# A change to a kernel

A Trainium2 kernel in Tile. Each change is traced through the code before it is run; then its result is given, and at the end why.

## The inputs

From the reference program:

~~~python
kernel_name = 'mk_gnn_preln_d1_gnn_r8_06bf6d'
_drawn_inputs = setup_inputs
def setup_inputs(seed: int=0):
    np.random.seed(seed)
    _w = jnp.asarray
    def _rec_inputs():
        import jax
        import jax.numpy as jnp
        _gk = jax.random.key(seed)
        x = -0.0003713 + 1 * jax.random.normal(jax.random.fold_in(_gk, 1), (12500, 256), jnp.float32)
        _s = jax.random.randint(jax.random.fold_in(_gk, 2), (100000,), 0, 12500, jnp.int32)
        _d = jax.random.randint(jax.random.fold_in(_gk, 3), (100000,), 0, 12500, jnp.int32)
        _loop = jnp.arange(12500, dtype=jnp.int32)
        src = jnp.concatenate([_s, _d, _loop])
        dst = jnp.concatenate([_d, _s, _loop])
        _o = jnp.argsort(dst, stable=True)
        src = src[_o]
        dst = dst[_o]
        edge_type_8 = jax.random.randint(jax.random.fold_in(_gk, 12), (212500,), 0, 8, jnp.int32)
        return (x, src, dst, edge_type_8)
    x, src, dst, edge_type_8 = _rec_inputs()
    def _L0_gnn_setup():
        import jax, jax.numpy as jnp
        import numpy as np
        N_NODES = 6250
        N_EDGES = 100000
        IN_FEAT = 256
        OUT_FEAT = 256
        NUM_RELS = 8
        ALPHA = 0.5
        key = jax.random.key(seed)
        k1, k2, k3, k4, k5, k6 = jax.random.split(key, 6)
        x = jax.random.normal(k1, (N_NODES, IN_FEAT), dtype=jnp.float32)
        edge_index = jax.random.randint(k2, (2, N_EDGES), 0, N_NODES, dtype=jnp.int64)
        edge_type = jax.random.randint(k3, (N_EDGES,), 0, NUM_RELS, dtype=jnp.int64)
        gain = float(np.sqrt(2.0))
        lim_w = gain * float(np.sqrt(6.0 / (IN_FEAT + OUT_FEAT)))
        weight = jax.random.uniform(k4, (NUM_RELS, IN_FEAT, OUT_FEAT), dtype=jnp.float32, minval=-lim_w, maxval=lim_w)
        loop_weight = jax.random.uniform(k5, (IN_FEAT, OUT_FEAT), dtype=jnp.float32, minval=-lim_w, maxval=lim_w)
        h_bias = jnp.zeros((OUT_FEAT,), dtype=jnp.float32)
        return {'edge_index': edge_index, 'x': x, 'edge_type': edge_type, 'weight': weight, 'h_bias': h_bias, 'loop_weight': loop_weight}
    _L0_gnn_all = _L0_gnn_setup()
    _L0_gnn_in = {k: v for k, v in _L0_gnn_all.items() if k in ('weight', 'h_bias', 'loop_weight')}
    del _L0_gnn_all
    return {'x': x, 'src': src, 'dst': dst, 'edge_type_8': edge_type_8, 'L0_gnn_weight': _L0_gnn_in['weight'], 'L0_gnn_h_bias': _L0_gnn_in['h_bias'], 'L0_gnn_loop_weight': _L0_gnn_in['loop_weight']}
def setup_inputs(seed=0):
    import zlib
    import numpy as np
    out = dict(_drawn_inputs(seed))
    spreads = {'L0_gnn_h_bias': (0.0, 0.31)}
    factors = {}
    for name, (base, spread) in spreads.items():
        noise = np.random.default_rng([zlib.crc32(name.encode()), seed]).standard_normal(out[name].shape)
        drawn = base * np.exp(spread * noise) if base else spread * noise
        out[name] = jnp.asarray(drawn.astype(out[name].dtype))
    for name, factor in factors.items():
        out[name] = (out[name] * factor).astype(out[name].dtype)
    return out
~~~

## The kernel

This version passes the check below.

~~~python
import dataclasses
from contextlib import ExitStack
import concourse.bass as bass
import concourse.tile as tile
from concourse import mybir
from concourse.masks import make_identity, make_lower_triangular
from concourse._compat import with_exitstack
F32 = mybir.dt.float32
BF16 = mybir.dt.bfloat16
I32 = mybir.dt.int32
AF = mybir.ActivationFunctionType
ALU = mybir.AluOpType
AX = mybir.AxisListType
PSUM = bass.MemoryType.PSUM
DRAM = bass.MemoryType.DRAM
SYNC_DEP = mybir.DependencyInfo(mybir.DependencyClass.Sync, mybir.DependencyReason.DATA)
DVE = mybir.EngineType.DVE
P = 128
EPS = 1e-5
ALPHA = 0.5
XG = 4
WIN = 16
GROUP = 128
SLOTS = 6
CLEARED = 3
RING = GROUP * SLOTS
MSGS = 41
AHEAD = 38
QUAD = 4
PAIR = 2
BATCH = 4
ROWS = 6
FIRST = 4
SPLIT = 5
LATE = 8
PREP = 30
REGS = 16
class Plan:
    def __init__(self, N, E):
        self.NT = NT = -(-E // P)
        slack = 6.5 * (E / 4) ** 0.5 / P + 1.0
        self.rate = rate = E / (N * P)
        self.low = [(1 / rate, -slack / rate), (1.1 / rate, -(2.0 + 0.1 * E / P) / rate)]
        self.high = [(1 / rate, slack / rate)]
        self.starts = list(range(0, N, GROUP))
        self.ends = self.starts[1:] + [N]
        self.NG = NG = len(self.starts)
        self.last = [
            min([NT - 1, *(int((e + 2 - b) / a) + 1 for a, b in self.low)]) for e in self.ends]
        self.last = [min(NT - 1, t + (PAIR - 1 - t) % PAIR) for t in self.last]
        self.last[-1] = NT - 1
        a, b = self.high[0]
        self.first = [max(0, int((s - WIN - 2 - b) / a) - 1) if s else 0 for s in self.starts]
def general_path(tc, x, src, dst, etype, bias, out, h32, w, wl, ident):
    nc = tc.nc
    N, D = x.shape
    E = src.shape[0]
    KC = D // P
    R = w.shape[2] // D
    with tc.tile_pool(name="gd", bufs=1, space=DRAM) as gd, \
            tc.tile_pool(name="gc", bufs=1) as gc, \
            tc.tile_pool(name="gs", bufs=1) as gs, \
            tc.tile_pool(name="gp", bufs=1, space=PSUM) as gp:
        hx = gd.tile([N * R, D], F32, name="hx")
        acc = gd.tile([N + P, D], F32, name="gacc")
        before = gc.tile([P, P], F32, name="before")
        make_lower_triangular(nc, before, val=1.0, diag=False)
        spare = gc.tile([P, 1], F32, name="spare")
        nc.gpsimd.iota(spare, pattern=[[0, 1]], base=N, channel_multiplier=1,
                       allow_small_or_imprecise_dtypes=True)
        bias_bc = gc.tile([P, D], F32, name="bias_bc")
        nc.sync.dma_start(
            bias_bc, bass.AP(tensor=bias.tensor, offset=bias.offset, ap=[[0, P], [1, D]]))
        def at(a, start, n):
            return a[start : start + n] if isinstance(start, int) else a[bass.ds(start, n)]
        def nodes(d0, n):
            hr = gs.tile([P, D], F32, name="g_hr")
            nc.sync.dma_start(hr[:n], at(h32, d0, n))
            xr = gs.tile([P, D], F32, name="g_xr")
            nc.sync.dma_start(xr[:n], at(x, d0, n))
            pt = gp.tile([P, KC, P], F32, name="g_pt")
            for c in range(KC):
                nc.tensor.transpose(pt[:, c, :n], hr[:n, c * P : (c + 1) * P], ident[:n, :n])
            ht = gs.tile([P, KC, P], F32, name="g_ht")
            nc.vector.tensor_copy(ht[:, :, :n], pt[:, :, :n])
            ph = gp.tile([P, D], F32, name="g_ph")
            for c in range(KC):
                nc.tensor.matmul(ph[:n], ht[:, c, :n], wl[:, c, :], start=(c == 0), stop=(c == KC - 1))
            nc.vector.tensor_add(xr[:n], xr[:n], ph[:n])
            nc.vector.tensor_add(xr[:n], xr[:n], bias_bc[:n])
            nc.sync.dma_start(at(acc, d0, n), xr[:n])
            hs = gs.tile([P, R, D], F32, name="g_hs")
            for r in range(R):
                pr = gp.tile([P, D], F32, name="g_pr")
                for c in range(KC):
                    nc.tensor.matmul(
                        pr[:n], ht[:, c, :n], w[:, c, r * D : (r + 1) * D],
                        start=(c == 0), stop=(c == KC - 1))
                nc.vector.tensor_copy(hs[:n, r, :], pr[:n])
            nc.sync.dma_start(
                at(hx.rearrange("(n r) d -> n r d", r=R), d0, n), hs[:n])
        def edges(e0, n):
            column = [[1, n], [1, 1]]
            c = {}
            for name, a in (("s", src), ("d", dst), ("t", etype)):
                i = gs.tile([P, 1], I32, name=f"g_{name}")
                nc.sync.dma_start(i[:n], at(a, e0, n).rearrange("(p q) -> p q", q=1))
                c[name] = gs.tile([P, 1], F32, name=f"g_{name}f")
                nc.vector.tensor_copy(c[name][:n], i[:n])
            row = gs.tile([P, P], I32, name="g_row")
            nc.sync.dma_start(row[:n, :n], at(dst, e0, n).unsqueeze(0).to_broadcast([n, n]))
            same = gs.tile([P, P], F32, name="g_same")
            nc.vector.tensor_copy(same[:n, :n], row[:n, :n])
            nc.vector.tensor_scalar(same[:n, :n], same[:n, :n], c["d"][:n], None, op0=ALU.is_equal)
            earlier = gs.tile([P, P], F32, name="g_earlier")
            nc.vector.tensor_mul(earlier[:n, :n], same[:n, :n], before[:n, :n])
            moved = gs.tile([P, 1], F32, name="g_moved")
            nc.vector.tensor_reduce(moved[:n], earlier[:n, :n], AX.X, ALU.max)
            away = gs.tile([P, 1], F32, name="g_away")
            nc.vector.tensor_sub(away[:n], spare[:n], c["d"][:n])
            nc.vector.tensor_mul(away[:n], away[:n], moved[:n])
            to = gs.tile([P, 1], I32, name="g_to")
            nc.vector.tensor_add(to[:n], away[:n], c["d"][:n])
            of = gs.tile([P, 1], I32, name="g_of")
            nc.vector.scalar_tensor_tensor(
                of[:n], c["s"][:n], float(R), c["t"][:n], op0=ALU.mult, op1=ALU.add)
            m = gs.tile([P, D], F32, name="g_m")
            nc.gpsimd.indirect_dma_start(
                out=m[:n], out_offset=None, in_=hx[:, :],
                in_offset=bass.IndirectOffsetOnAxis(ap=of[:n, 0:1], axis=0))
            ps = gp.tile([P, D], F32, name="g_ps")
            nc.tensor.matmul(ps[:n], same[:n, :n], m[:n], start=True, stop=True)
            ss = gs.tile([P, D], F32, name="g_ss")
            nc.vector.tensor_copy(ss[:n], ps[:n])
            nc.gpsimd.indirect_dma_start(
                out=acc[:, :], out_offset=bass.IndirectOffsetOnAxis(ap=to[:n, 0:1], axis=0),
                in_=ss[:n], in_offset=None, compute_op=ALU.add)
        for body, total in ((nodes, N), (edges, E)):
            if total // P:
                with tc.For_i(0, total // P * P, P) as i:
                    body(i, P)
            if total % P:
                body(total // P * P, total % P)
        nc.sync.dma_start(out, acc[:N])
@with_exitstack
def kernel_body(
    ctx: ExitStack,
    tc: tile.TileContext,
    x: bass.AP,
    src: bass.AP,
    dst: bass.AP,
    etype: bass.AP,
    weight: bass.AP,
    bias: bass.AP,
    loop_weight: bass.AP,
    out: bass.AP,
):
    nc = tc.nc
    N, D = x.shape
    E = src.shape[0]
    R = weight.shape[0]
    KC = D // P
    C = R * WIN
    assert C <= P and KC * C <= 512
    plan = Plan(N, E)
    NJ = N // P
    NM = NJ * P
    NR = N - NM
    NT = plan.NT
    NTF = E // P
    EL = E - (NT - 1) * P
    NB = -(-NT // P)
    scale = ALPHA**0.5
    loop_scale = (1.0 - ALPHA) ** 0.5
    dram = ctx.enter_context(tc.tile_pool(name="dram", bufs=1, space=DRAM))
    h32 = dram.tile([N, D], F32, name="h32")
    htab = dram.tile([N, 3 * D], BF16, name="htab")
    const = ctx.enter_context(tc.tile_pool(name="const", bufs=1))
    ident = const.tile([P, P], F32, name="ident")
    iota_i = const.tile([P, C], I32, name="iota_i")
    iota_f = const.tile([P, C], F32, name="iota_f")
    eps = const.tile([P, 1], F32, name="eps")
    ones = const.tile([P, 1], F32, name="ones")
    zero = const.tile([P, 1], F32, name="zero")
    bias_bc = const.tile([P, D], F32, name="bias_bc")
    w = const.tile([P, KC, R * D], F32, name="w")
    wl = const.tile([P, KC, D], F32, name="wl")
    gidx = const.tile([P, NB * P], I32, name="gidx")
    col = const.tile([P, NB * P], F32, name="col")
    low = const.tile([P, NB], F32, name="low")
    high = const.tile([P, NB], F32, name="high")
    counts = const.tile([P, NB], F32, name="counts")
    flag = const.tile([1, 1], I32, name="flag")
    NK = -(-N // RING)
    wraps = const.tile([P, NK], F32, name="wraps")
    def edges(t):
        return P if t < NTF else EL
    with ExitStack() as main:
        ring = main.enter_context(tc.tile_pool(name="ringp", bufs=1))
        acc = ring.tile([P, KC, R, RING + 2 * WIN], F32, name="acc")
        ep = main.enter_context(tc.tile_pool(name="ep", bufs=2))
        rowp = main.enter_context(tc.tile_pool(name="rowp", bufs=ROWS))
        splitp = main.enter_context(tc.tile_pool(name="splitp", bufs=2))
        small = main.enter_context(tc.tile_pool(name="small", bufs=4))
        msgs = main.enter_context(tc.tile_pool(name="msgs", bufs=MSGS))
        ohs = main.enter_context(tc.tile_pool(name="ohs", bufs=3))
        dense = main.enter_context(tc.tile_pool(name="dense", bufs=2))
        rows = main.enter_context(tc.tile_pool(name="rows", bufs=3))
        ps_e = main.enter_context(tc.tile_pool(name="ps_e", bufs=5, space=PSUM))
        ps_d = main.enter_context(tc.tile_pool(name="ps_d", bufs=1, space=PSUM))
        ps_o = main.enter_context(tc.tile_pool(name="ps_o", bufs=2, space=PSUM))
        msg, oh, offsets, kind = {}, {}, {}, {}
        added, zeroed = {}, {}
        state = {"h32": None, "htab": None}
        def load_indices(b):
            nat = {}
            for name, a, pad in (("s", src, 0), ("d", dst, -1), ("t", etype, 0)):
                n = ep.tile([P, P], I32, name=f"nat_{name}")
                full = min(P, NTF - b * P)
                if full < P:
                    nc.vector.memset(n, pad)
                e0 = b * P * P
                if full:
                    nc.sync.dma_start(
                        n[:full, :], a[e0 : e0 + full * P].rearrange("(p q) -> p q", q=P))
                if full < P and NTF < NT:
                    nc.sync.dma_start(
                        n[full : full + 1, :EL], a[NTF * P : E].rearrange("(p q) -> p q", p=1))
                nat[name] = n
            return nat
        def put(b, cols, dtype_f, to):
            pt = ps_d.tile([P, D], F32, tag="pt", name="ptr")
            nc.tensor.transpose(pt[:, :P], cols, ident)
            nc.vector.tensor_copy(to[:, b * P : (b + 1) * P], pt[:, :P])
        def sources(b, nat):
            sf = ep.tile([P, P], F32, name="sf")
            nc.vector.tensor_copy(sf, nat["s"])
            put(b, sf, I32, gidx)
        def columns(b, nat):
            base = small.tile([P, 1], F32, name="base")
            nc.vector.tensor_scalar(
                base, nat["d"][:, 0:1], low[:, b : b + 1], high[:, b : b + 1], op0=ALU.max, op1=ALU.min)
            rel = ep.tile([P, P], F32, name="rel")
            nc.vector.tensor_scalar(rel, nat["d"], base, None, op0=ALU.subtract)
            ok = ep.tile([P, P], F32, name="ok")
            nc.vector.tensor_scalar(ok, rel, 0.0, None, op0=ALU.is_ge)
            nc.vector.scalar_tensor_tensor(ok, rel, float(WIN), ok, op0=ALU.is_lt, op1=ALU.mult)
            nc.vector.scalar_tensor_tensor(rel, nat["t"], float(WIN), rel, op0=ALU.mult, op1=ALU.add)
            nc.vector.scalar_tensor_tensor(rel, rel, 1.0, ok, op0=ALU.add, op1=ALU.mult)
            nc.vector.tensor_reduce(counts[:, b : b + 1], ok, AX.X, ALU.add)
            put(b, rel, F32, col)
            return base
        def places(b, base):
            wrapped = small.tile([P, NK], F32, name="wrapped")
            nc.vector.tensor_scalar(wrapped, wraps, base, None, op0=ALU.is_lt)
            turns = small.tile([P, 1], F32, name="turns")
            nc.vector.tensor_reduce(turns, wrapped, AX.X, ALU.add)
            pos = small.tile([P, 1], F32, name="pos")
            nc.vector.scalar_tensor_tensor(pos, turns, float(-RING), base, op0=ALU.mult, op1=ALU.add)
            pt = ps_d.tile([P, D], F32, tag="pt", name="ptr")
            nc.tensor.transpose(pt[0:1, :P], pos, ident)
            offs = small.tile([1, P], I32, name="offs")
            nc.vector.tensor_copy(offs, pt[0:1, :P])
            return offs
        def verdict():
            count = small.tile([P, 1], F32, name="count")
            nc.vector.tensor_reduce(count, counts, AX.X, ALU.add)
            pc = ps_d.tile([P, D], F32, tag="pt", name="ptr")
            nc.tensor.matmul(pc[0:1, 0:1], count, ones, start=True, stop=True)
            nc.vector.tensor_scalar(flag, pc[0:1, 0:1], float(E), None, op0=ALU.not_equal)
            state["general"] = nc.values_load(flag[0:1, 0:1], min_val=0, max_val=1)
        place = {}
        def prepare(b):
            got = {}
            return [
                lambda: got.update(load_indices(b)),
                lambda: sources(b, got),
                lambda: got.update(base=columns(b, got)),
                lambda: place.update({b: places(b, got["base"])}),
            ] + [verdict] * (b == NB - 1)
        x_main = x[:NM].rearrange("(p j) d -> p j d", p=P)
        h_main = h32[:NM].rearrange("(p j) d -> p j d", p=P)
        t_main = htab[:NM].rearrange("(p j) d -> p j d", p=P)
        groups = [(j, min(XG, NJ - j), P) for j in range(0, NJ, XG)]
        if NR:
            groups.insert(1, (NJ, 1, NR))
        def moments(rows_, n, k, name):
            stats = small.tile([P, BATCH, 6], F32, name=f"{name}stats")
            mv = small.tile([P, BATCH, 2], F32, name=f"{name}mv")
            for j in range(k):
                nc.vector.bn_stats(stats[:n, j, :], rows_[j])
            for j in range(k):
                nc.vector.bn_aggr(mv[:n, j, :], stats[:n, j, :])
            rstd = small.tile([P, BATCH], F32, name=f"{name}rstd")
            nc.scalar.activation(rstd[:n, :k], mv[:n, :k, 1], AF.Sqrt, bias=eps[:n], scale=1.0)
            shift = small.tile([P, BATCH], F32, name=f"{name}shift")
            def after():
                nc.vector.reciprocal(rstd[:n, :k], rstd[:n, :k])
                nc.vector.scalar_tensor_tensor(
                    shift[:n, :k], mv[:n, :k, 0], -1.0, rstd[:n, :k], op0=ALU.mult, op1=ALU.mult)
                for j in range(k):
                    nc.scalar.activation(
                        rows_[j], rows_[j], AF.Relu, bias=shift[:n, j : j + 1], scale=rstd[:n, j : j + 1])
            return after
        xts = {}
        def load_rows(i):
            if i < len(groups):
                j0, nj, n = groups[i]
                xts[i] = rowp.tile([P, XG, D], F32, name="xt")
                if n == P:
                    nc.sync.dma_start(xts[i][:, :nj, :], x_main[:, j0 : j0 + nj, :])
                else:
                    nc.sync.dma_start(xts[i][:n, 0, :], x[NM:])
        def norm_rows(i):
            j0, nj, n = groups[i]
            xt = xts.pop(i)
            after = moments([xt[:n, j, :] for j in range(nj)], n, nj, "n_")
            def rest():
                after()
                if n == P:
                    nc.sync.dma_start(h_main[:, j0 : j0 + nj, :], xt[:, :nj, :])
                else:
                    nc.sync.dma_start(h32[NM:], xt[:n, 0, :])
                load_rows(i + ROWS - 2)
            return rest
        def load_split(i):
            if i < len(groups):
                j0, nj, n = groups[i]
                xts[i] = rowp.tile([P, XG, D], F32, name="xt")
                if n == P:
                    nc.sync.dma_start(xts[i][:, :nj, :], h_main[:, j0 : j0 + nj, :])
                else:
                    nc.sync.dma_start(xts[i][:n, 0, :], h32[NM:])
        def split_rows(i):
            j0, nj, n = groups[i]
            got = {}
            def parts(k):
                return got["ht"][:n, :nj, k * D : (k + 1) * D]
            def first():
                load_split(i + 2)
                got["xt"] = xts.pop(i)
                got["h"] = got["xt"][:n, :nj, :]
                got["ht"] = splitp.tile([P, XG, 3 * D], BF16, name="ht")
                nc.scalar.activation(parts(0), got["h"], AF.Copy)
            def second():
                nc.vector.tensor_sub(got["h"], got["h"], parts(0))
                nc.scalar.activation(parts(1), got["h"], AF.Copy)
            def third():
                nc.vector.tensor_sub(parts(2), got["h"], parts(1))
            def fourth():
                if n == P:
                    nc.sync.dma_start(t_main[:, j0 : j0 + nj, :], got["ht"][:, :nj, :])
                else:
                    nc.sync.dma_start(htab[NM:], got["ht"][:n, 0, :])
            return [first, second, third, fourth]
        def gather(t):
            n = edges(t)
            if t % QUAD:
                kind[t] = kind[t - 1]
            elif state["htab"] is not None and t >= state["htab"] + LATE:
                kind[t] = "split"
            elif state["h32"] is not None and t >= state["h32"] + LATE:
                kind[t] = "h"
            else:
                kind[t] = "x"
            table = {"split": htab, "h": h32, "x": x}[kind[t]]
            if kind[t] == "split":
                msg[t] = msgs.tile([P, 3 * D], BF16, tag="msg", name="msg")
            else:
                msg[t] = msgs.tile([P, D], F32, tag="msg", name="msg")
            nc.gpsimd.indirect_dma_start(
                out=msg[t][:n], out_offset=None, in_=table[:, :],
                in_offset=bass.IndirectOffsetOnAxis(ap=gidx[:n, t : t + 1], axis=0))
        def onehots(t):
            n = min(QUAD, NT - t)
            which = BF16 if kind[t] == "split" else F32
            o = ohs.tile([P, QUAD, C], which, tag="oh", name="oh")
            nc.vector.tensor_tensor(
                o[:, :n, :], iota_f.unsqueeze(1).to_broadcast([P, n, C]),
                col[:, t : t + n].unsqueeze(2).to_broadcast([P, n, C]), op=ALU.is_equal)
            for i in range(n):
                oh[t + i] = o[:, i, :]
        def load_offsets(t0):
            n = min(REGS, NT - t0)
            b, q = divmod(t0, P)
            _, vals = nc.values_load_multi_w_load_instructions(
                place[b][0:1, q : q + n], engines=[DVE], min_val=0, max_val=RING - 1,
                skip_runtime_bounds_check_because="clamped to the ring where it is computed")
            for i, v in enumerate(vals):
                offsets[t0 + i] = v
        def edge_sums(t):
            n = edges(t)
            m, o = msg.pop(t), oh.pop(t)
            K = 3 if kind[t] == "split" else 1
            if t % PAIR == 0:
                sums["ps"] = ps_e.tile([P, PAIR, KC, R, WIN], F32, name="ps")
            ps = sums["ps"][:, t % PAIR]
            for c in range(KC):
                for k in range(K):
                    nc.tensor.matmul(
                        ps[:, c].rearrange("p r d -> p (r d)"),
                        m[:n, k * D + c * P : k * D + (c + 1) * P], o[:n],
                        start=(k == 0), stop=(k == K - 1))
            return ps
        sums = {}
        order = RING + WIN
        def add_sums(t, ps):
            a = acc[:, :, :, bass.ds(offsets.pop(t), WIN)]
            a = dataclasses.replace(a, dep_tracking_offset=order)
            i = nc.vector.tensor_tensor(a, a, ps, op=ALU.add)
            added[t] = i.ins
            for g in range(1, plan.NG):
                if plan.first[g] == t:
                    assert not plan.first[g] or (g, "slot") in zeroed
                    for k in [k for k in zeroed if k[0] == g or k[1] == "wrap"]:
                        tc.add_manual_dep(
                            i.ins, zeroed.pop(k).name, SYNC_DEP, reason="columns are empty")
        def clear(g):
            s0 = plan.starts[g] % RING
            a = acc[:, :, :, s0 : s0 + GROUP].rearrange("p c r d -> p (c r) d")
            i = nc.scalar.activation(a, zero.unsqueeze(2).to_broadcast([P, KC * R, GROUP]), AF.Copy)
            zeroed[g, "slot"] = i.ins
        got = {}
        def group_ahead(g):
            d0, n = plan.starts[g], plan.ends[g] - plan.starts[g]
            def begin():
                got["h", g] = rows.tile([P, D], F32, name="hr")
                nc.sync.dma_start(got["h", g][:n], h32[d0 : d0 + n])
                got["x", g] = rows.tile([P, D], F32, name="xr")
                nc.sync.dma_start(got["x", g][:n], x[d0 : d0 + n])
            def own():
                pst = ps_d.tile([P, KC, P], F32, tag="pt", name="pst")
                for c in range(KC):
                    nc.tensor.transpose(
                        pst[:, c, :n], got["h", g][:n, c * P : (c + 1) * P], ident[:n, :n])
                got["self", g] = dense.tile([P, KC, GROUP], F32, name="self_t")
                nc.scalar.activation(got["self", g][:, :, :n], pst[:, :, :n], AF.Copy)
                xr = got["x", g]
                nc.vector.tensor_add(xr[:n], xr[:n], bias_bc[:n])
            return [(0.0, begin), (0.4, own)]
        def group_work(g):
            d0, n = plan.starts[g], plan.ends[g] - plan.starts[g]
            s0 = d0 % RING
            first_dep = [True]
            def wrap():
                i = nc.vector.tensor_add(
                    acc[:, :, :, 0:WIN], acc[:, :, :, 0:WIN], acc[:, :, :, RING : RING + WIN])
                tc.add_manual_dep(i.ins, added[plan.last[g]].name, SYNC_DEP, reason="sums complete")
                i = nc.vector.memset(acc[:, :, :, RING : RING + WIN], 0.0)
                zeroed[g, "wrap"] = i.ins
            def product(r, c):
                if (r, c) == (R, 0):
                    got["out", g] = ps_o.tile([P, D], F32, name="po")
                if r == R:
                    lhs, rhs = got["self", g][:, c, :n], wl[:, c, :]
                else:
                    lhs, rhs = acc[:, c, r, s0 : s0 + n], w[:, c, r * D : (r + 1) * D]
                i = nc.tensor.matmul(got["out", g][:n], lhs, rhs, start=(r == R and c == 0),
                                     stop=(r == R - 1 and c == KC - 1))
                if r < R and first_dep[0]:
                    first_dep[0] = False
                    tc.add_manual_dep(i.ins, added[plan.last[g]].name, SYNC_DEP, reason="sums complete")
            def finish():
                xr = got.pop(("x", g))
                nc.vector.tensor_add(xr[:n], xr[:n], got["out", g][:n])
                nc.sync.dma_start(out[d0 : d0 + n], xr[:n])
                if g + SLOTS < plan.NG:
                    clear(g + SLOTS)
            work = [(0.0, wrap)] if s0 == 0 and g else []
            for r in [R, *range(R)]:
                for c in range(KC):
                    work.append((0.55, lambda r=r, c=c: product(r, c)))
            work.append((0.0, finish))
            return work
        with tc.manual_schedule():
            load = prepare(0)
            load[0]()
            for i in range(ROWS - 2):
                load_rows(i)
            make_identity(nc, ident)
            nc.gpsimd.iota(iota_i, pattern=[[1, C]], base=1, channel_multiplier=0)
            tid = small.tile([P, NB], I32, name="tid")
            nc.gpsimd.iota(tid, pattern=[[P, NB]], base=0, channel_multiplier=1)
            for k in range(NK):
                nc.gpsimd.memset(wraps[:, k : k + 1], (k + 1) * RING - 0.5)
            nc.vector.memset(eps, EPS)
            nc.vector.memset(ones, 1.0)
            nc.vector.memset(zero, 0.0)
            load[1]()
            for t in range(min(AHEAD, NT)):
                gather(t)
            for bound, lines in ((low, plan.low), (high, plan.high)):
                whole = small.tile([P, NB], I32, name="whole")
                f = small.tile([P, NB], F32, name="bound_f")
                nc.vector.tensor_scalar(f, tid, *lines[0], op0=ALU.mult, op1=ALU.add)
                for a, b in lines[1:]:
                    other = small.tile([P, NB], F32, name="bound_o")
                    nc.vector.tensor_scalar(other, tid, a, b, op0=ALU.mult, op1=ALU.add)
                    nc.vector.tensor_max(f, f, other)
                nc.vector.tensor_scalar(
                    whole, f, 0.0, float(max(0, N - WIN)), op0=ALU.max, op1=ALU.min)
                nc.vector.tensor_copy(bound, whole)
            load[2]()
            nc.vector.tensor_copy(iota_f, iota_i)
            for f in load[3:]:
                f()
            nc.vector.memset(acc[:, :, :, RING:].rearrange("p c r d -> p (c r) d"), 0.0)
            for g in range(min(CLEARED, plan.NG)):
                clear(g)
            background = [(4 * (g - CLEARED), lambda g=g: clear(g))
                          for g in range(CLEARED, min(SLOTS, plan.NG))]
            done = {"norm": 0, "weights": False}
            def load_weights():
                nc.sync.dma_start(
                    bias_bc, bass.AP(tensor=bias.tensor, offset=bias.offset, ap=[[0, P], [1, D]]))
                for c in range(KC):
                    nc.sync.dma_start(
                        w[:, c, :].rearrange("p (r o) -> p r o", r=R),
                        weight[:, c * P : (c + 1) * P, :].rearrange("r p o -> p r o"))
                    nc.sync.dma_start(wl[:, c, :], loop_weight[c * P : (c + 1) * P, :])
            def scale_weights():
                for c in range(KC):
                    nc.scalar.mul(w[:, c, :], w[:, c, :], scale)
                    nc.scalar.mul(wl[:, c, :], wl[:, c, :], loop_scale)
                done["weights"] = True
            def norms_end(t):
                state["h32"] = t + AHEAD
                load_weights()
                load_split(0)
                load_split(1)
                background.append((t + 6, scale_weights))
                at = t + AHEAD + 1
                for i in range(len(groups)):
                    for k, f in enumerate(split_rows(i)):
                        background.append((at + 2 * k, f))
                    at += SPLIT
                background.append((at + 4, lambda: state.update(htab=at + 4 + AHEAD)))
                background.sort(key=lambda a: a[0])
            def blocks_ahead(t):
                if (t + AHEAD + PREP) % P == 0 and t + AHEAD + PREP < NT:
                    for k, f in enumerate(prepare((t + AHEAD + PREP) // P)):
                        background.append((t + 5 * k, f))
                    background.sort(key=lambda a: a[0])
            def batch(t):
                ts = [t + i for i in range(BATCH) if kind.get(t + i) == "x"]
                runs = [[i for i in ts if edges(i) == P], [i for i in ts if edges(i) < P]]
                return [moments([msg[i][: edges(i), :] for i in run], edges(run[0]), len(run), "e_")
                        for run in runs if run]
            queue = []
            waiting = []
            next_group = 0
            load_offsets(0)
            after = []
            for i in range(min(FIRST, len(groups) - 1)):
                after.append(norm_rows(i))
                if len(after) > 1:
                    after.pop(0)()
            done["norm"] = min(FIRST, len(groups) - 1)
            for t in range(0, 2 * BATCH, BATCH):
                after += batch(t)
                while len(after) > 1:
                    after.pop(0)()
            onehots(0)
            for t in range(NT):
                if t + AHEAD < NT:
                    gather(t + AHEAD)
                blocks_ahead(t)
                for f in after:
                    f()
                after = []
                if t % BATCH == BATCH - 1:
                    after = batch(t + 1 + BATCH)
                elif done["norm"] < len(groups):
                    for i in range(1 if NT > 400 else 20):
                        if done["norm"] < len(groups):
                            after.append(norm_rows(done["norm"]))
                            done["norm"] += 1
                    if NT <= 400:
                        for f in after:
                            f()
                        after = []
                    if done["norm"] == len(groups):
                        for f in after:
                            f()
                        after = []
                        norms_end(t)
                if t % QUAD == 1 and t + QUAD - 1 < NT:
                    onehots(t + QUAD - 1)
                if t % REGS == 0 and t + REGS < NT:
                    load_offsets(t + REGS)
                ps = edge_sums(t)
                while background and background[0][0] <= t:
                    background.pop(0)[1]()
                budget = total = 0.0
                for until, c, _ in queue:
                    total += c
                    budget = max(budget, total / max(1, until - t) + 1e-9)
                while queue and (budget > 0 or t >= queue[0][0]):
                    _, c, f = queue.pop(0)
                    budget -= c
                    f()
                waiting.append((t, ps))
                if len(waiting) == PAIR or t == NT - 1:
                    for one in waiting:
                        add_sums(*one)
                    waiting = []
                while (next_group < plan.NG and plan.last[next_group] <= t
                       and (done["weights"] or (NT <= 400 and done["norm"] == len(groups)))):
                    g = next_group
                    while background and NT <= 400:
                        background.pop(0)[1]()
                    until = plan.first[g + SLOTS] - 1 if g + SLOTS < plan.NG else NT - 1
                    work = [] if g else group_ahead(0)
                    work += group_work(g)
                    if g + 1 < plan.NG:
                        work[-8:-8] = group_ahead(g + 1)
                    for c, f in work:
                        queue.append((min(until, t + int(GROUP * plan.rate)), c, f))
                    next_group += 1
            while background:
                background.pop(0)[1]()
            while queue:
                queue.pop(0)[2]()
    with tc.If(state["general"]):
        general_path(tc, x, src, dst, etype, bias, out, h32, w, wl, ident)
_INS = ['x', 'src', 'dst', 'edge_type_8', 'L0_gnn_weight', 'L0_gnn_h_bias', 'L0_gnn_loop_weight']
def kernel(**inputs):
    import numpy as _np
    import concourse.bacc as _bacc
    import concourse.tile as _tile
    from concourse import mybir as _mybir
    from concourse.bass_utils import run_bass_kernel_spmd as _run
    nc = _bacc.Bacc("TRN2", target_bir_lowering=False, num_devices=1)
    arrays, args = {}, []
    for name in _INS:
        a = _np.ascontiguousarray(inputs[name])
        arrays[f"in_{name}_dram"] = a
        args.append(nc.dram_tensor(f"in_{name}_dram", a.shape, _mybir.dt.from_np(a.dtype), kind="ExternalInput").ap())
    shape = tuple(inputs["x"].shape)
    args.append(nc.dram_tensor("out_0_dram", shape, _mybir.dt.float32, kind="ExternalOutput").ap())
    with _tile.TileContext(nc) as tc:
        kernel_body(tc, *args)
    r = _run(nc, [arrays], core_ids=[0])
    return r.results[0]["out_0_dram"]
~~~

## The check

Each version is built for the chip and then run in the instruction-level simulator with its race detector on. The run must end, and the outputs must be finite and agree with the reference within bounds. A version can fail by a data race, a semaphore race, a deadlock, NaN or inf, wrong values, a read of memory that it has not written, or a refusal by the build. The simulator fills memory that was never written with NaN and refuses most reads of bytes that still belong to an earlier tile. Tile gives a tile its slot at its first write; tiles of one tag take their slots in the order in which the code first writes them, while other ready work may be reordered; a deadlock over slots is found when the kernel is built. The race detector takes semaphore waits and drains, with what follows from them, as order. Queue order serves between TensorE's matmuls and transposes, except in the row-tile case below; on another engine it does not order a compute instruction's write after an earlier compute instruction's read, whatever the distance. It also counts as data races, when nothing orders them, two engines on one PSUM bank and 32-partition quadrant, reads included; two matmuls from different row tiles of one tiling mode into one bank and quadrant; and two Pool instructions in which different Q7 cores both read or both write the same 16 partitions, the cores being counted from each operand's start partition. A wait on an engine's compute instruction covers its earlier compute instructions. Most reads of SBUF or PSUM bytes last written under another tensor's name are refused, padding included.

## Change 1, to the kernel above

~~~diff
--- before.py
+++ after.py
@@ -19,12 +19,12 @@
 EPS = 1e-5
 ALPHA = 0.5
 XG = 4
-WIN = 16
+WIN = 22
 GROUP = 128
 SLOTS = 6
 CLEARED = 3
 RING = GROUP * SLOTS
-MSGS = 41
+MSGS = 40
 AHEAD = 38
 QUAD = 4
 PAIR = 2
@@ -37,18 +37,19 @@
 REGS = 16
 class Plan:
     def __init__(self, N, E):
-        self.NT = NT = -(-E // P)
-        slack = 6.5 * (E / 4) ** 0.5 / P + 1.0
-        self.rate = rate = E / (N * P)
-        self.low = [(1 / rate, -slack / rate), (1.1 / rate, -(2.0 + 0.1 * E / P) / rate)]
+        self.NT = -(-E // P)
+        self.NU = NU = -(-self.NT // PAIR)
+        U = PAIR * P
+        slack = 6.5 * (E / 4) ** 0.5 / U + 1.0
+        self.rate = rate = E / (N * U)
+        self.low = [(1 / rate, -slack / rate), (1.1 / rate, -(1.5 + 0.1 * E / U) / rate)]
         self.high = [(1 / rate, slack / rate)]
         self.starts = list(range(0, N, GROUP))
         self.ends = self.starts[1:] + [N]
-        self.NG = NG = len(self.starts)
+        self.NG = len(self.starts)
         self.last = [
-            min([NT - 1, *(int((e + 2 - b) / a) + 1 for a, b in self.low)]) for e in self.ends]
-        self.last = [min(NT - 1, t + (PAIR - 1 - t) % PAIR) for t in self.last]
-        self.last[-1] = NT - 1
+            min([NU - 1, *(int((e + 2 - b) / a) + 1 for a, b in self.low)]) for e in self.ends]
+        self.last[-1] = NU - 1
         a, b = self.high[0]
         self.first = [max(0, int((s - WIN - 2 - b) / a) - 1) if s else 0 for s in self.starts]
 def general_path(tc, x, src, dst, etype, bias, out, h32, w, wl, ident):
@@ -161,7 +162,7 @@
     R = weight.shape[0]
     KC = D // P
     C = R * WIN
-    assert C <= P and KC * C <= 512
+    assert KC * C <= 512
     plan = Plan(N, E)
     NJ = N // P
     NM = NJ * P
@@ -169,7 +170,11 @@
     NT = plan.NT
     NTF = E // P
     EL = E - (NT - 1) * P
-    NB = -(-NT // P)
+    U = PAIR * P
+    NU = plan.NU
+    NUF = E // U
+    EU = E - NUF * U
+    NB = -(-NU // P)
     scale = ALPHA**0.5
     loop_scale = (1.0 - ALPHA) ** 0.5
     dram = ctx.enter_context(tc.tile_pool(name="dram", bufs=1, space=DRAM))
@@ -177,7 +182,6 @@
     htab = dram.tile([N, 3 * D], BF16, name="htab")
     const = ctx.enter_context(tc.tile_pool(name="const", bufs=1))
     ident = const.tile([P, P], F32, name="ident")
-    iota_i = const.tile([P, C], I32, name="iota_i")
     iota_f = const.tile([P, C], F32, name="iota_f")
     eps = const.tile([P, 1], F32, name="eps")
     ones = const.tile([P, 1], F32, name="ones")
@@ -185,8 +189,8 @@
     bias_bc = const.tile([P, D], F32, name="bias_bc")
     w = const.tile([P, KC, R * D], F32, name="w")
     wl = const.tile([P, KC, D], F32, name="wl")
-    gidx = const.tile([P, NB * P], I32, name="gidx")
-    col = const.tile([P, NB * P], F32, name="col")
+    gidx = const.tile([P, NB * PAIR * P], I32, name="gidx")
+    col = const.tile([P, NB, PAIR, P], F32, name="col")
     low = const.tile([P, NB], F32, name="low")
     high = const.tile([P, NB], F32, name="high")
     counts = const.tile([P, NB], F32, name="counts")
@@ -195,14 +199,17 @@
     wraps = const.tile([P, NK], F32, name="wraps")
     def edges(t):
         return P if t < NTF else EL
+    def place_of(t):
+        u, i = divmod(t, PAIR)
+        return u // P, i, u % P
     with ExitStack() as main:
         ring = main.enter_context(tc.tile_pool(name="ringp", bufs=1))
         acc = ring.tile([P, KC, R, RING + 2 * WIN], F32, name="acc")
-        ep = main.enter_context(tc.tile_pool(name="ep", bufs=2))
+        ep = main.enter_context(tc.tile_pool(name="ep", bufs=1))
         rowp = main.enter_context(tc.tile_pool(name="rowp", bufs=ROWS))
         splitp = main.enter_context(tc.tile_pool(name="splitp", bufs=2))
         small = main.enter_context(tc.tile_pool(name="small", bufs=4))
-        msgs = main.enter_context(tc.tile_pool(name="msgs", bufs=MSGS))
+        msgs = main.enter_context(tc.tile_pool(name="msgs", bufs=MSGS // PAIR))
         ohs = main.enter_context(tc.tile_pool(name="ohs", bufs=3))
         dense = main.enter_context(tc.tile_pool(name="dense", bufs=2))
         rows = main.enter_context(tc.tile_pool(name="rows", bufs=3))
@@ -215,40 +222,41 @@
         def load_indices(b):
             nat = {}
             for name, a, pad in (("s", src, 0), ("d", dst, -1), ("t", etype, 0)):
-                n = ep.tile([P, P], I32, name=f"nat_{name}")
-                full = min(P, NTF - b * P)
+                n = ep.tile([P, U], I32, name=f"nat_{name}")
+                full = min(P, NUF - b * P)
                 if full < P:
                     nc.vector.memset(n, pad)
-                e0 = b * P * P
+                e0 = b * P * U
                 if full:
                     nc.sync.dma_start(
-                        n[:full, :], a[e0 : e0 + full * P].rearrange("(p q) -> p q", q=P))
-                if full < P and NTF < NT:
+                        n[:full, :], a[e0 : e0 + full * U].rearrange("(p q) -> p q", q=U))
+                if full < P and EU:
                     nc.sync.dma_start(
-                        n[full : full + 1, :EL], a[NTF * P : E].rearrange("(p q) -> p q", p=1))
+                        n[full : full + 1, :EU], a[NUF * U : E].rearrange("(p q) -> p q", p=1))
                 nat[name] = n
             return nat
-        def put(b, cols, dtype_f, to):
+        def put(cols, to):
             pt = ps_d.tile([P, D], F32, tag="pt", name="ptr")
-            nc.tensor.transpose(pt[:, :P], cols, ident)
-            nc.vector.tensor_copy(to[:, b * P : (b + 1) * P], pt[:, :P])
+            for i in range(PAIR):
+                nc.tensor.transpose(pt[:, i * P : (i + 1) * P], cols[:, i * P : (i + 1) * P], ident)
+            nc.vector.tensor_copy(to, pt[:, : PAIR * P])
         def sources(b, nat):
-            sf = ep.tile([P, P], F32, name="sf")
+            sf = ep.tile([P, U], F32, tag="part", name="sf")
             nc.vector.tensor_copy(sf, nat["s"])
-            put(b, sf, I32, gidx)
+            put(sf, gidx[:, b * PAIR * P : (b + 1) * PAIR * P])
         def columns(b, nat):
             base = small.tile([P, 1], F32, name="base")
             nc.vector.tensor_scalar(
                 base, nat["d"][:, 0:1], low[:, b : b + 1], high[:, b : b + 1], op0=ALU.max, op1=ALU.min)
-            rel = ep.tile([P, P], F32, name="rel")
+            rel = ep.tile([P, U], F32, name="rel")
             nc.vector.tensor_scalar(rel, nat["d"], base, None, op0=ALU.subtract)
-            ok = ep.tile([P, P], F32, name="ok")
+            ok = ep.tile([P, U], F32, tag="part", name="ok")
             nc.vector.tensor_scalar(ok, rel, 0.0, None, op0=ALU.is_ge)
             nc.vector.scalar_tensor_tensor(ok, rel, float(WIN), ok, op0=ALU.is_lt, op1=ALU.mult)
             nc.vector.scalar_tensor_tensor(rel, nat["t"], float(WIN), rel, op0=ALU.mult, op1=ALU.add)
             nc.vector.scalar_tensor_tensor(rel, rel, 1.0, ok, op0=ALU.add, op1=ALU.mult)
             nc.vector.tensor_reduce(counts[:, b : b + 1], ok, AX.X, ALU.add)
-            put(b, rel, F32, col)
+            put(rel, col[:, b, :, :].rearrange("p i u -> p (i u)"))
             return base
         def places(b, base):
             wrapped = small.tile([P, NK], F32, name="wrapped")
@@ -364,53 +372,68 @@
             else:
                 kind[t] = "x"
             table = {"split": htab, "h": h32, "x": x}[kind[t]]
-            if kind[t] == "split":
-                msg[t] = msgs.tile([P, 3 * D], BF16, tag="msg", name="msg")
-            else:
-                msg[t] = msgs.tile([P, D], F32, tag="msg", name="msg")
+            if t % PAIR == 0:
+                if kind[t] == "split":
+                    both = msgs.tile([P, PAIR, 3 * D], BF16, tag="msg", name="msg")
+                else:
+                    both = msgs.tile([P, PAIR, D], F32, tag="msg", name="msg")
+                for i in range(PAIR):
+                    msg[t + i] = both[:, i, :]
+            b, i, u = place_of(t)
+            at = (b * PAIR + i) * P + u
             nc.gpsimd.indirect_dma_start(
                 out=msg[t][:n], out_offset=None, in_=table[:, :],
-                in_offset=bass.IndirectOffsetOnAxis(ap=gidx[:n, t : t + 1], axis=0))
+                in_offset=bass.IndirectOffsetOnAxis(ap=gidx[:n, at : at + 1], axis=0))
         def onehots(t):
             n = min(QUAD, NT - t)
             which = BF16 if kind[t] == "split" else F32
-            o = ohs.tile([P, QUAD, C], which, tag="oh", name="oh")
-            nc.vector.tensor_tensor(
-                o[:, :n, :], iota_f.unsqueeze(1).to_broadcast([P, n, C]),
-                col[:, t : t + n].unsqueeze(2).to_broadcast([P, n, C]), op=ALU.is_equal)
+            o = ohs.tile([P, QUAD // PAIR, PAIR, C], which, tag="oh", name="oh")
+            b, _, u = place_of(t)
+            k = 0
+            for v, i in ((n // PAIR, PAIR), (1, n % PAIR)):
+                if v and i:
+                    cols = col[:, b, :i, u + k : u + k + v].rearrange("p i u -> p u i")
+                    nc.vector.tensor_tensor(
+                        o[:, k : k + v, :i, :],
+                        iota_f.unsqueeze(1).unsqueeze(1).to_broadcast([P, v, i, C]),
+                        cols.unsqueeze(3).to_broadcast([P, v, i, C]), op=ALU.is_equal)
+                    k += v
             for i in range(n):
-                oh[t + i] = o[:, i, :]
-        def load_offsets(t0):
-            n = min(REGS, NT - t0)
-            b, q = divmod(t0, P)
+                oh[t + i] = o[:, i // PAIR, i % PAIR, :]
+        def load_offsets(u0):
+            n = min(REGS, NU - u0)
+            b, q = divmod(u0, P)
             _, vals = nc.values_load_multi_w_load_instructions(
                 place[b][0:1, q : q + n], engines=[DVE], min_val=0, max_val=RING - 1,
                 skip_runtime_bounds_check_because="clamped to the ring where it is computed")
             for i, v in enumerate(vals):
-                offsets[t0 + i] = v
+                offsets[u0 + i] = v
         def edge_sums(t):
             n = edges(t)
             m, o = msg.pop(t), oh.pop(t)
             K = 3 if kind[t] == "split" else 1
             if t % PAIR == 0:
-                sums["ps"] = ps_e.tile([P, PAIR, KC, R, WIN], F32, name="ps")
-            ps = sums["ps"][:, t % PAIR]
+                bank = ps_e.tile([P, 512], F32, name="ps")
+                sums["ps"] = bank[:, : KC * C].rearrange("p (c r d) -> p c r d", c=KC, r=R)
+            ps = sums["ps"]
+            end = t == NT - 1 or t % PAIR == PAIR - 1
             for c in range(KC):
                 for k in range(K):
                     nc.tensor.matmul(
                         ps[:, c].rearrange("p r d -> p (r d)"),
                         m[:n, k * D + c * P : k * D + (c + 1) * P], o[:n],
-                        start=(k == 0), stop=(k == K - 1))
+                        start=(t % PAIR == 0 and c == 0 and k == 0),
+                        stop=(end and c == KC - 1 and k == K - 1))
             return ps
         sums = {}
         order = RING + WIN
-        def add_sums(t, ps):
-            a = acc[:, :, :, bass.ds(offsets.pop(t), WIN)]
+        def add_sums(u, ps):
+            a = acc[:, :, :, bass.ds(offsets.pop(u), WIN)]
             a = dataclasses.replace(a, dep_tracking_offset=order)
             i = nc.vector.tensor_tensor(a, a, ps, op=ALU.add)
-            added[t] = i.ins
+            added[u] = i.ins
             for g in range(1, plan.NG):
-                if plan.first[g] == t:
+                if plan.first[g] == u:
                     assert not plan.first[g] or (g, "slot") in zeroed
                     for k in [k for k in zeroed if k[0] == g or k[1] == "wrap"]:
                         tc.add_manual_dep(
@@ -478,6 +501,7 @@
             for i in range(ROWS - 2):
                 load_rows(i)
             make_identity(nc, ident)
+            iota_i = ohs.tile([P, C], I32, tag="oh", name="iota_i")
             nc.gpsimd.iota(iota_i, pattern=[[1, C]], base=1, channel_multiplier=0)
             tid = small.tile([P, NB], I32, name="tid")
             nc.gpsimd.iota(tid, pattern=[[P, NB]], base=0, channel_multiplier=1)
@@ -537,8 +561,8 @@
                 background.append((at + 4, lambda: state.update(htab=at + 4 + AHEAD)))
                 background.sort(key=lambda a: a[0])
             def blocks_ahead(t):
-                if (t + AHEAD + PREP) % P == 0 and t + AHEAD + PREP < NT:
-                    for k, f in enumerate(prepare((t + AHEAD + PREP) // P)):
+                if (t + AHEAD + PREP) % U == 0 and t + AHEAD + PREP < NT:
+                    for k, f in enumerate(prepare((t + AHEAD + PREP) // U)):
                         background.append((t + 5 * k, f))
                     background.sort(key=lambda a: a[0])
             def batch(t):
@@ -547,7 +571,6 @@
                 return [moments([msg[i][: edges(i), :] for i in run], edges(run[0]), len(run), "e_")
                         for run in runs if run]
             queue = []
-            waiting = []
             next_group = 0
             load_offsets(0)
             after = []
@@ -586,8 +609,8 @@
                         norms_end(t)
                 if t % QUAD == 1 and t + QUAD - 1 < NT:
                     onehots(t + QUAD - 1)
-                if t % REGS == 0 and t + REGS < NT:
-                    load_offsets(t + REGS)
+                if t % (PAIR * REGS) == 0 and t // PAIR + REGS < NU:
+                    load_offsets(t // PAIR + REGS)
                 ps = edge_sums(t)
                 while background and background[0][0] <= t:
                     background.pop(0)[1]()
@@ -599,23 +622,22 @@
                     _, c, f = queue.pop(0)
                     budget -= c
                     f()
-                waiting.append((t, ps))
-                if len(waiting) == PAIR or t == NT - 1:
-                    for one in waiting:
-                        add_sums(*one)
-                    waiting = []
-                while (next_group < plan.NG and plan.last[next_group] <= t
+                u = t // PAIR
+                whole = t % PAIR == PAIR - 1 or t == NT - 1
+                if whole:
+                    add_sums(u, ps)
+                while (whole and next_group < plan.NG and plan.last[next_group] <= u
                        and (done["weights"] or (NT <= 400 and done["norm"] == len(groups)))):
                     g = next_group
                     while background and NT <= 400:
                         background.pop(0)[1]()
-                    until = plan.first[g + SLOTS] - 1 if g + SLOTS < plan.NG else NT - 1
+                    until = PAIR * plan.first[g + SLOTS] - 1 if g + SLOTS < plan.NG else NT - 1
                     work = [] if g else group_ahead(0)
                     work += group_work(g)
                     if g + 1 < plan.NG:
                         work[-8:-8] = group_ahead(g + 1)
                     for c, f in work:
-                        queue.append((min(until, t + int(GROUP * plan.rate)), c, f))
+                        queue.append((min(until, t + int(GROUP * plan.rate * PAIR)), c, f))
                     next_group += 1
             while background:
                 background.pop(0)[1]()
~~~

### Trace

1. The diff, hunk by hunk.
- Constants: WIN 16→22, MSGS 41→40.
- Plan: `first`/`last` count units of 256 edges.
- Assert: `C <= P` is dropped. C = 176 and KC*C = 352.
- New U, NU, NUF, EU; NB counts blocks of units.
- Const: `iota_i` leaves, `gidx` is [P, NB*256], `col` is [P, NB, 2, P].
- Pools: `ep` bufs 1, `msgs` bufs 20 with paired tiles.
- `load_indices`/`put`/`sources`/`columns`: rows of 256, tag "part" shared, two transposes per PSUM tile.
- `gather`/`onehots`: paired tiles and a permuted view of `col`.
- `load_offsets`, `edge_sums`, `add_sums`: one offset, bank and add per unit.
- `iota_i` takes tag "oh".
- Loop: cadence of blocks, offsets, adds and groups.

2. Sizes. N = 12500 and E = 212500 give NT = 1661, NTF = 1660, EL = 20, NU = 831, NUF = 830, EU = 20, NB = 7, NK = 17. Block 6 has `full` = 830-768 = 62; the whole tile is memset first, 62 rows load, and row 62 takes `a[212480:212500]`. Padded dst -1 gives rel < 0, so `ok` is 0. All index bytes are written.

3. SBUF bytes per partition, 32-byte padding.
- acc 16*812*4 = 51968; ep 5*1024 = 5120; rowp 24576; splitp 12288.
- msgs 20*3072 = 61440; ohs 3*2816 = 8448; dense 2048; rows 6144. Subtotal 172032.
- const: ident 512, iota_f 704, three scalars 96, bias 1024, w 16384, wl 2048, gidx 7168, col 7168, low/high/counts 96, flag 32, wraps 96 = 35328.
- small: base, turns, pos, count 128; wrapped 96; offs 512; two moment sets 384; tid, whole and two bounds 128 = 1248, times 4 = 4992.
- Total 212352. The Trainium skill's SBUF page leaves about 208 KiB, 212992. The old sum is 211744. It fits with 640 bytes left, a thin margin.

4. PSUM: 5 + 1 + 2 = 8 banks. `bank` is exactly 2048 bytes; the view uses 1408.

5. Does the index layout agree? Row = unit, column = edge in unit. The transpose of half i puts edge q of unit u at `pt[q, i*128+u]`, copied to `gidx` column b*256+i*128+u. The gather reads `(b * PAIR + i) * P + u`. For t = 257: u = 128, b = 1, i = 1, column 384. Same cell. `col[:, b, i, u]` matches as well.

6. `onehots`. For t = 4: n = 4, v = 2, i = 2, u = 2; the permuted view gives (unit, half), and `oh[t+i]` reads `[i // PAIR, i % PAIR]`. For t = 1660: n = 1, the first pair has v = 0, the second is (1, 1) and writes `o[:, 0:1, :1, :]`; `oh[1660]` reads just that. `in1` has three free dims; the Trainium skill's VectorE operand page names three 3-D patterns for tensor-tensor, and its SBUF page takes the partitions separately, from dim 0. Legal.

7. Can the one bank per unit lose sums? `start` is true only at even t, c = 0, k = 0. It is the first matmul of the unit and clears the whole bank on the four quadrants, since M = 128. The c = 1 half (columns 176 to 351) then starts without `start`: bits are clear, so it overwrites. At odd t both halves find set bits and add. The Trainium skill's PSUM page names this idiom as sound for disjoint columns. Another matmul into that bank in between would spoil it, but products use `ps_o` and transposes `ps_d`. Unit 830 has only t = 1660, where t is even, so `start` is given, K = 20 and `end` holds. No row-tile mix lands in one bank. Closed.

8. Message slots. Before the loop, 38 gathers fill pairs 0 to 18. At t = 0 `gather(38)` takes pair 19, the twentieth slot; t = 1 fills its other half. At t = 2 `gather(40)` needs pair 0, whose last reader was `edge_sums(1)`, traced earlier. No cycle. `kind` changes only at multiples of 4, so a pair has one dtype. `msg[1661]` is made, but `kind.get(1661)` is absent and it is never read.

9. `ep` with one buffer. `sf` is read by the transposes in `sources`, which precede `ok` in `columns`; `ok` then takes the slot. Block 1 loads at t = 188, long after block 0's reads. `iota_i` is written by Pool and read by the copy into `iota_f` before `onehots(0)`, with three slots. It closes.

10. Ready in time? Block 1: sources t = 193, first use by `gather(256)` at t = 218; columns t = 198, used at t = 253; places t = 203, used by `load_offsets(128)` at t = 224. The last offset load is t = 1600 with u0 = 816, n = 15. Live registers peak at 32 as before, because each load follows the use of 16.

11. Window and bounds. A unit escapes 22 nodes only if 21 interior nodes hold at most 254 edges; the mean is 357 with deviation about 18, so that is remote, and `flag` would send it to the general path. Position at most 767, plus 22 = 789, below 812; the tracking window 790 to 811 also fits. Base is clamped to 12478, which reaches node 12499. The steep low bound leaves 1.5 units (22.6 nodes) plus 10% of the remainder, against a spread near 0.94*sqrt(k) nodes. Good.

12. Ring reuse. Slack is 6.85 units and a unit spans 15.06 nodes. `last[g]` is about 8.5g+16, `first[g+6]` about 8.5g+41, so 25 units lie between. `until` = 2*first-1 is the latest t at which `clear` can run, before the add at 2*first+1, so the assert holds. The first three clears precede the loop; groups 3 to 5 clear by t = 8, while first[3] is about 16 units. The first product that reads `acc` and the wrap still hang on `added[plan.last[g]]`, recorded before the group is queued, since `whole` guards the while. The extension of 22 columns is folded by `wrap` and re-zeroed, popped at the next `first`. At the end u = 830 = `last[-1]`, and `added[830]` exists.

13. DVE adds still conflict with each other at the shared tracking columns, so read-modify-writes of overlapping windows are ordered; `a` is in SBUF and only `ps` in PSUM.

14. Weighing. No fault was followed to a failure. The riskiest new access is the c = 1 half written without `start`, closed by the whole-bank clear of the unit's first matmul. The remaining doubt is the 640-byte margin. The forecast is that the version passes.

Verdict before the run: it passes the check (chance of passing: 85 in 100).

### Result

The version passed the check. It also gave the right result on a Trainium2 chip.

## Why change 1 passed

A near version was refused by the build:

~~~text
ValueError: Not enough space for pool "rows" with 6 kb per partition, max_allocated=0 in MemoryType.SB. There was 4.78125 kb per partition left
  Pool allocated at kernel.py:216
  line 664, in kernel: kernel_body(tc, *args)
~~~

From that version to this one:

~~~diff
--- before.py
+++ after.py
@@ -183,5 +183,4 @@
     const = ctx.enter_context(tc.tile_pool(name="const", bufs=1))
     ident = const.tile([P, P], F32, name="ident")
-    iota_i = const.tile([P, C], I32, name="iota_i")
     iota_f = const.tile([P, C], F32, name="iota_f")
     eps = const.tile([P, 1], F32, name="eps")
@@ -243,5 +242,5 @@
             nc.vector.tensor_copy(to, pt[:, : PAIR * P])
         def sources(b, nat):
-            sf = ep.tile([P, U], F32, name="sf")
+            sf = ep.tile([P, U], F32, tag="part", name="sf")
             nc.vector.tensor_copy(sf, nat["s"])
             put(sf, gidx[:, b * PAIR * P : (b + 1) * PAIR * P])
@@ -252,5 +251,5 @@
             rel = ep.tile([P, U], F32, name="rel")
             nc.vector.tensor_scalar(rel, nat["d"], base, None, op0=ALU.subtract)
-            ok = ep.tile([P, U], F32, name="ok")
+            ok = ep.tile([P, U], F32, tag="part", name="ok")
             nc.vector.tensor_scalar(ok, rel, 0.0, None, op0=ALU.is_ge)
             nc.vector.scalar_tensor_tensor(ok, rel, float(WIN), ok, op0=ALU.is_lt, op1=ALU.mult)
@@ -503,4 +502,5 @@
                 load_rows(i)
             make_identity(nc, ident)
+            iota_i = ohs.tile([P, C], I32, tag="oh", name="iota_i")
             nc.gpsimd.iota(iota_i, pattern=[[1, C]], base=1, channel_multiplier=0)
             tid = small.tile([P, NB], I32, name="tid")
~~~

The tightest place is SBUF. The printed tiles sum to 212352 bytes per partition, against the Trainium skill's SBUF figure of about 208 KiB (212992).

The near version kept `iota_i` in `const` (176 × 4 = 704 bytes). It also gave `sf` and `ok` separate [P, 256] tiles in `ep`, 1024 bytes more. Pool "rows" then asked for 6144 bytes with 4.78125 KiB (4896) left, 1248 short.

This version frees 704 + 1024 = 1728 bytes, so 6624 are there when "rows" is placed and 480 remain. Neither saving alone covers 1248.

Both reuses are sound. `sf` is last read by the transposes in `sources`, before `columns` first writes `ok`. `iota_i` borrows one of three "oh" slots of 2816 bytes, adds nothing to that pool, and is last read by `nc.vector.tensor_copy(iota_f, iota_i)`, traced before `onehots(0)`.

The deciding rule, that a pool must fit in what is left, comes from the message.

The shared PSUM bank holds by `start=(t % PAIR == 0 and c == 0 and k == 0)`. The skill's PSUM page says that this clears the whole bank in the written quadrants, so the second half overwrites once and then adds. A `start` per half or per tile would clear bits that another half still needs; not run.

The trace in hindsight. The forecast was right. Step 3 decided it by adding the space in bytes, step 9 by testing the shared slots, and step 7 by testing the bank.

Step 3 is false in its margin, "with 640 bytes left". Its tile total of 212352 recounts correctly. The near version's tiles before "rows" sum to 207936, and the message leaves 4896, so 212832 bytes are available to these pools and the margin is 480. What takes the other 160 bytes is not printed. Step 14 repeats the false 640.

The result settles the doubt over the fit. The window and bound estimates of step 11 were tried only on the inputs that were run.

To carry over. When a change widens tiles close to the SBUF limit, add every pool in bytes and count what each shared tag or moved scratch tile saves. Then check that each slot's old contents are last read before the new tile's first write.
